# A change to a kernel

A Trainium2 kernel in Tile for eight cores. Each change is traced through the code before it is run; then its result is given, and at the end why.

## The inputs

From the reference program:

~~~python
kernel_name = 'mk_conv_seq_d1_conv_nchw256_70c581'
~~~

The reference program's inputs, by name, type and shape, before any split over the cores:

~~~text
x: bfloat16 [8, 256, 160, 160]
L0_conv_fusion_w: bfloat16 [256, 1024]
L0_conv_fusion_b: bfloat16 [256]
L0_conv_bn1_g: bfloat16 [256]
L0_conv_bn1_b: bfloat16 [256]
L0_conv_bn1_m: bfloat16 [256]
L0_conv_bn1_v: bfloat16 [256]
L0_conv_sa_w: bfloat16 [1, 2, 7, 7]
L0_conv_ca_w1: bfloat16 [16, 256]
L0_conv_ca_w2: bfloat16 [256, 16]
L0_conv_proj_w: bfloat16 [1024, 256]
L0_conv_proj_b: bfloat16 [1024]
L0_conv_bn2_g: bfloat16 [1024]
L0_conv_bn2_b: bfloat16 [1024]
L0_conv_bn2_m: bfloat16 [1024]
L0_conv_bn2_v: bfloat16 [1024]
~~~

## The kernel

This version passes the check below.

~~~python
import numpy as np
import concourse.bass as bass
from concourse import mybir
from concourse.expressions import smax, smin
from concourse.libnrt import (
    PhysicalAddress,
    get_dma_mask_from_physical,
    logical_to_physical_core_id,
)
BF = mybir.dt.bfloat16
F32 = mybir.dt.float32
ALU = mybir.AluOpType
ACTF = mybir.ActivationFunctionType
AX = mybir.AxisListType
POOL = mybir.EngineType.Pool
PE, DVE, ACT, SP = (mybir.EngineType.PE, mybir.EngineType.DVE, mybir.EngineType.Activation, mybir.EngineType.SP)
NIMG = 8
NB = 4
NX = 3
CRED = 2
EPS = 1e-5
def input_shard_spec():
    return {}
def kernel(tc, ins, outs):
    nc = tc.nc
    out = outs[0]
    x = ins["x"]
    pre = "L0_conv_"
    pid = nc.sync.partition_id()
    pid_a = nc.scalar.partition_id()
    groups = [list(range(8))]
    table = np.zeros((8, 80, 16), np.float32)
    for r in range(8):
        for j in range(16):
            if 0 <= 10 * r - 3 + j < 80:
                table[r, :, j] = 1.0
    mask_d = nc.inline_tensor(table, name="rowmask")
    from contextlib import ExitStack
    with ExitStack() as es:
        cp = es.enter_context(tc.sbuf_pool(name="const", bufs=1))
        rp = es.enter_context(tc.sbuf_pool(name="recv", bufs=1))
        ps = es.enter_context(tc.psum_pool(name="ps", bufs=2))
        ps1 = es.enter_context(tc.psum_pool(name="ps1", bufs=1))
        recvs = [rp.tile([128, 7, 1600], BF, name=f"recv{i}") for i in range(NB)]
        ev_t = rp.tile([128, 8, 128], F32, name="ev")
        xms = [rp.tile([128, 2, 20, 160], BF, name=f"xm{i}") for i in range(NX)]
        xh = rp.tile([128, 2, 12, 160], BF, name="xh")
        def load_x(b, eng, p):
            xv = x[b].rearrange("(t p) h w -> p t h w", p=128)
            eng.dma_start(out=xms[b % NX][:], in_=xv[:, :, bass.ds(p * 20, 20), :])
        def load_h(b, eng, p):
            xv = x[b].rearrange("(t p) h w -> p t h w", p=128)
            eng.dma_start(out=xh[:, :, 0:6], in_=xv[:, :, bass.ds(smax(p * 20 - 6, 0), 6), :])
            eng.dma_start(out=xh[:, :, 6:12], in_=xv[:, :, bass.ds(smin(p * 20 + 20, 154), 6), :])
        es_setup = ExitStack()
        sp = es_setup.enter_context(tc.sbuf_pool(name="setup", bufs=1))
        fw = sp.tile([128, 2, 4, 256], BF, name="fw")
        nc.scalar.dma_start(out=fw[:], in_=ins[pre + "fusion_w"].rearrange("(o p) (s c) -> p o s c", p=128, s=4))
        load_x(0, nc.sync, pid)
        load_h(0, nc.sync, pid)
        bnr = sp.tile([50, 128], BF, name="bnr")
        for i, n in enumerate(["fusion_b", "bn1_g", "bn1_b", "bn1_m", "bn1_v"]):
            nc.scalar.dma_start(out=bnr[2 * i : 2 * i + 2, :], in_=ins[pre + n].rearrange("(k p) -> k p", p=128))
        for i, n in enumerate(["proj_b", "bn2_g", "bn2_b", "bn2_m", "bn2_v"]):
            nc.scalar.dma_start(out=bnr[10 + 8 * i : 18 + 8 * i, :], in_=ins[pre + n].rearrange("(k p) -> k p", p=128))
        sawT = sp.tile([7, 14], BF, name="sawT")
        nc.gpsimd.dma_start(out=sawT[:], in_=ins[pre + "sa_w"].rearrange("a m y x -> x (a m y)"))
        w1 = sp.tile([16, 256], BF, name="w1")
        nc.gpsimd.dma_start(out=w1[:], in_=ins[pre + "ca_w1"][:, :])
        w2 = sp.tile([128, 2, 16], BF, name="w2")
        nc.gpsimd.dma_start(out=w2[:], in_=ins[pre + "ca_w2"].rearrange("(o p) k -> p o k", p=128))
        mask = cp.tile([80, 16], F32, name="mask")
        nc.sync.dma_start(out=mask[:], in_=mask_d[bass.ds(pid, 1), :, :].rearrange("a p j -> (a p) j"))
        pw = sp.tile([128, 8, 256], BF, name="pw")
        nc.scalar.dma_start(out=pw[:], in_=ins[pre + "proj_w"].rearrange("(k p) c -> p k c", p=128))
        ones_f = sp.tile([128, 176], F32, name="ones_f")
        nc.vector.memset(ones_f[:], 1.0)
        id_f = cp.tile([128, 128], F32, name="id_f")
        nc.gpsimd.affine_select(out=id_f[:], in_=ones_f[:, :128], pattern=[[1, 128]], compare_op=ALU.is_equal,
                                fill=0.0, base=0, channel_multiplier=-1)
        id_b = cp.tile([128, 128], BF, name="id_b")
        nc.vector.tensor_copy(out=id_b[:], in_=id_f[:])
        idn_b = cp.tile([128, 128], BF, name="idn_b")
        nc.vector.tensor_scalar(out=idn_b[:], in0=id_f[:], scalar1=-1.0, scalar2=None, op0=ALU.mult)
        iw = sp.tile([7, 176], BF, name="iw")
        nc.gpsimd.affine_select(out=iw[:], in_=ones_f[0:7, :], pattern=[[1, 176]], compare_op=ALU.is_equal,
                                fill=0.0, base=-80, channel_multiplier=-1)
        mean_c = cp.tile([128, 1], BF, name="mean_c")
        nc.vector.memset(mean_c[:], 1.0 / 256.0)
        ones_b = cp.tile([80, 128], BF, name="ones_b")
        nc.vector.memset(ones_b[:], 1.0)
        sign = [[1, 1, 1, 1], [1, 1, -1, -1], [1, -1, 1, -1], [1, -1, -1, 1]]
        wT = cp.tile([128, 4, 2, 256], BF, name="wT")
        for ph in range(4):
            pt = ps.tile([128, 2, 2, 128], F32, name="pt", tag="mm")
            for ct in range(2):
                for ot in range(2):
                    for s in range(4):
                        nc.tensor.matmul(pt[:, ct, ot, :], lhsT=fw[:, ot, s, ct * 128 : (ct + 1) * 128],
                                         rhs=(id_b if sign[ph][s] > 0 else idn_b)[:],
                                         start=(s == 0), stop=(s == 3))
            nc.vector.tensor_copy(out=wT[:, ph].rearrange("p t o -> p (t o)"), in_=pt[:].rearrange("p a b c -> p (a b c)"))
        bnp = ps1.tile([128, 50], BF, name="bnp", tag="sm")
        nc.tensor.transpose(bnp[:], bnr[:], id_b[0:50, 0:50])
        vt = sp.tile([128, 50], F32, name="vt")
        nc.vector.tensor_copy(out=vt[:], in_=bnp[:])
        sc1 = cp.tile([128, 2], F32, name="sc1")
        bi1 = cp.tile([128, 2], F32, name="bi1")
        sc2 = cp.tile([128, 8], F32, name="sc2")
        bi2 = cp.tile([128, 8], F32, name="bi2")
        for (o, n, sc, bi, half_bias) in ((0, 2, sc1, bi1, 1.0), (10, 8, sc2, bi2, 0.5)):
            cols = [vt[:, o + i * n : o + (i + 1) * n] for i in range(5)]
            cb, g, be, m, v = cols
            sd_ = sp.tile([128, n], F32, name=f"sd{o}")
            nc.vector.tensor_scalar(out=sd_[:], in0=v, scalar1=EPS, scalar2=None, op0=ALU.add)
            nc.scalar.sqrt(out=sd_[:], in_=sd_[:])
            nc.vector.reciprocal(out=sd_[:], in_=sd_[:])
            inv = sp.tile([128, n], F32, name=f"inv{o}")
            nc.vector.tensor_tensor(out=inv[:], in0=g, in1=sd_[:], op=ALU.mult)
            nc.vector.tensor_scalar(out=sc[:], in0=inv[:], scalar1=0.5, scalar2=None, op0=ALU.mult)
            t = sp.tile([128, n], F32, name=f"bt{o}")
            nc.vector.tensor_tensor(out=t[:], in0=cb, in1=m, op=ALU.subtract)
            nc.vector.tensor_tensor(out=t[:], in0=t[:], in1=inv[:], op=ALU.mult)
            nc.vector.tensor_tensor(out=t[:], in0=t[:], in1=be, op=ALU.add)
            nc.vector.tensor_scalar(out=bi[:], in0=t[:], scalar1=half_bias, scalar2=None, op0=ALU.mult)
        band = cp.tile([80, 14, 80], BF, name="band")
        for c0 in range(0, 80, 32):
            n = min(32, 80 - c0)
            bp = ps.tile([80, 32, 14], F32, name="bp", tag="mm")
            for k in range(n):
                co = c0 + k
                nc.tensor.matmul(bp[:, k, :], lhsT=iw[:, 83 - co : 163 - co], rhs=sawT[:], start=True, stop=True)
            nc.vector.tensor_copy(out=band[:, :, c0 : c0 + n], in_=bp[:, :n, :].rearrange("p c m -> p m c"))
        w1T = cp.tile([128, 2, 16], F32, name="w1T")
        w2T = cp.tile([16, 256], F32, name="w2T")
        w1p = ps1.tile([128, 2, 16], BF, name="w1p", tag="sm")
        for t in range(2):
            nc.tensor.transpose(w1p[:, t, :], w1[:, t * 128 : (t + 1) * 128], id_b[0:16, 0:16])
        nc.vector.tensor_copy(out=w1T[:], in_=w1p[:])
        w2p = ps1.tile([16, 2, 128], BF, name="w2p", tag="sm")
        for t in range(2):
            nc.tensor.transpose(w2p[:, t, :], w2[:, t, :], id_b[:])
        nc.vector.tensor_copy(out=w2T[:], in_=w2p[:].rearrange("k t o -> k (t o)"))
        pwT = cp.tile([128, 2, 1024], BF, name="pwT")
        for ct in range(2):
            pp = ps.tile([128, 1024], BF, name="pp", tag="mm")
            for k in range(8):
                nc.tensor.transpose(pp[:, k * 128 : (k + 1) * 128], pw[:, k, ct * 128 : (ct + 1) * 128], id_b[:])
            nc.scalar.copy(out=pwT[:, ct, :], in_=pp[:])
        es_setup.close()
        wp = es.enter_context(tc.sbuf_pool(name="work", bufs=2, reuse_waits="tile"))
        w1p_ = es.enter_context(tc.sbuf_pool(name="work1", bufs=1, reuse_waits="tile"))
        w3p = es.enter_context(tc.sbuf_pool(name="work3", bufs=3, reuse_waits="tile"))
        cc = es.enter_context(tc.collective(
            replica_groups=groups, shared_outs=[r[:] for r in recvs] + [ev_t[:]], sems=2 * NB + NIMG))
        rs, cs, bs = cc.sems[:NB], cc.sems[NB : 2 * NB], cc.sems[2 * NB :]
        fused_, fh_, so_, st_, mean_, mx_, sd_t, sb_, stT_, pws_, rt_ = ({} for _ in range(11))
        cred_inc = {}
        def conv1x1(n, which, ot):
            if n not in fused_:
                fused_[n] = w1p_.tile([128, 2, 10, 80], BF, name="fused")
                fh_[n] = w1p_.tile([128, 2, 6, 80], BF, name="fh")
            src, r0, rows, dst, d0 = {"h": (xh, 0, 6, fh_[n], 0), 0: (xms[n % NX], 0, 5, fused_[n], 0),
                                      1: (xms[n % NX], 10, 5, fused_[n], 5)}[which]
            acc = ps.tile([128, rows, 80], F32, name="acc", tag="mm")
            for k in range(8):
                ph, ct = k // 2, k % 2
                dy, dx = ph // 2, ph % 2
                nc.tensor.matmul(
                    acc[:], lhsT=wT[:, ph, ct, ot * 128 : (ot + 1) * 128],
                    rhs=src[:, ct, r0 + dy : r0 + 2 * rows : 2, dx::2],
                    start=(k == 0), stop=(k == 7))
            nc.scalar.activation(out=dst[:, ot, d0 : d0 + rows, :], in_=acc[:], func=ACTF.Relu,
                                 scale=sc1[:, ot : ot + 1], bias=bi1[:, ot : ot + 1])
        def row(n, j, ot):
            if j < 3:
                return fh_[n][:, ot, j, :]
            if j >= 13:
                return fh_[n][:, ot, j - 10, :]
            return fused_[n][:, ot, j - 3, :]
        def pool_rows(n, g):
            if g == 0:
                mean_[n] = ps1.tile([80, 16], F32, name="mean_p", tag="sm")
                mx_[n] = wp.tile([80, 16], F32, name="mx")
            tr = ps1.tile([80, 4, 2, 128], BF, name="tr")
            for k in range(4):
                for ot in range(2):
                    nc.tensor.transpose(tr[:, k, ot, :], row(n, 4 * g + k, ot), id_b[:])
            nc.vector.tensor_reduce(out=mx_[n][:, 4 * g : 4 * g + 4], in_=tr[:].rearrange("p k o c -> p k (o c)"),
                                    axis=AX.X, op=ALU.max)
            for j in range(4 * g, 4 * g + 4):
                for ot in range(2):
                    nc.tensor.matmul(mean_[n][:, j : j + 1], lhsT=row(n, j, ot), rhs=mean_c[:],
                                     start=(ot == 0), stop=(ot == 1))
        def conv7(n):
            mp = wp.tile([80, 2, 16], BF, name="mp")
            nc.vector.tensor_tensor(out=mp[:, 0, :], in0=mean_[n][:], in1=mask[:], op=ALU.mult)
            nc.vector.tensor_tensor(out=mp[:, 1, :], in0=mx_[n][:], in1=mask[:], op=ALU.mult)
            cv = ps1.tile([80, 10], F32, name="cv", tag="sm")
            for i in range(14):
                nc.tensor.matmul(cv[:], lhsT=band[:, i, :], rhs=mp[:, i // 7, i % 7 : i % 7 + 10],
                                 start=(i == 0), stop=(i == 13))
            sg = wp.tile([80, 10], F32, name="sg")
            nc.scalar.activation(out=sg[:], in_=cv[:], func=ACTF.Sigmoid)
            sd = w1p_.tile([80, 10, 80], BF, name="sd")
            nc.vector.tensor_tensor(out=sd[:], in0=id_b[0:80, 0:80].unsqueeze(1).to_broadcast([80, 10, 80]),
                                    in1=sg[:].unsqueeze(2).to_broadcast([80, 10, 80]), op=ALU.mult)
            sd_t[n] = sd
        def spatial(n):
            sb = ps.tile([128, 2, 512], F32, name="sb", tag="pair")
            for c in range(2):
                nc.tensor.matmul(sb[:, c, 0:400], lhsT=ones_b[:], rhs=sd_t[n][:, 5 * c : 5 * c + 5, :], start=True, stop=True)
            so = wp.tile([128, 2, 800], BF, name="so")
            st = wp.tile([128, 4], F32, name="st")
            for ot in range(2):
                nc.vector.scalar_tensor_tensor(
                    out=so[:, ot].rearrange("p (a b) -> p a b", a=2),
                    in0=fused_[n][:, ot].rearrange("p (a r) w -> p a (r w)", a=2), scalar=1.0,
                    in1=sb[:, :, 0:400], op0=ALU.mult, op1=ALU.mult, accum_out=st[:, ot : ot + 1])
            nc.vector.tensor_reduce(out=st[:, 2:4], in_=so[:], axis=AX.X, op=ALU.max)
            so_[n], st_[n] = so, st
        def stats(n):
            stp = ps1.tile([4, 128], F32, name="stp", tag="sm")
            nc.tensor.transpose(stp[:], st_[n][:], id_f[:])
            stT = wp.tile([4, 128], F32, name="stT")
            nc.vector.tensor_copy(out=stT[:], in_=stp[:])
            p0 = 32 * (n % 4)
            ev = ev_t[p0 : p0 + 4]
            inc = cc.remote_dma_broadcast_einops(ev, stT[:], remote_sem=bs[n], repeat="R p c -> S p R c")
            cc.wait_inc(bs[n], inc, acquire=[ev])
        def channel0(n):
            p0 = 32 * (n % 4)
            rt = ps.tile([128, 8, 4], F32, name="rt", tag="mm")
            for r in range(8):
                nc.tensor.transpose(rt[:, r, :], ev_t[p0 : p0 + 4, r, :], id_f[p0 : p0 + 4, p0 : p0 + 4])
            pv = wp.tile([128, 2, 2], F32, name="pv")
            nc.vector.tensor_reduce(out=pv[:, :, 0], in_=rt[:, :, 0:2].rearrange("p r k -> p k r"), axis=AX.X, op=ALU.add)
            nc.vector.tensor_reduce(out=pv[:, :, 1], in_=rt[:, :, 2:4].rearrange("p r k -> p k r"), axis=AX.X, op=ALU.max)
            nc.vector.tensor_scalar(out=pv[:, :, 0], in0=pv[:, :, 0], scalar1=1.0 / 6400.0, scalar2=None, op0=ALU.mult)
            rt_[n] = pv
        def channel1(n):
            pv = rt_[n]
            hpz = ps.tile([16, 2], F32, name="hpz", tag="mm")
            for t in range(2):
                nc.tensor.matmul(hpz[:], lhsT=w1T[:, t, :], rhs=pv[:, t, :], start=(t == 0), stop=(t == 1))
            hr = wp.tile([16, 2], F32, name="hr")
            hs = wp.tile([16, 1], F32, name="hs")
            nc.scalar.activation(out=hr[:], in_=hpz[:], func=ACTF.Relu, accum_out=hs[:])
            rt_[n] = hs
        def channel2(n):
            cm_p = ps.tile([128, 2], F32, name="cm_p", tag="mm")
            for t in range(2):
                nc.tensor.matmul(cm_p[:, t : t + 1], lhsT=w2T[:, t * 128 : (t + 1) * 128], rhs=rt_[n][:], start=True, stop=True)
            chm = wp.tile([128, 2], F32, name="chm")
            nc.scalar.activation(out=chm[:], in_=cm_p[:], func=ACTF.Sigmoid)
            w = wp.tile([128, 2, 1024], BF, name="pws")
            for t in range(2):
                nc.vector.tensor_scalar(out=w[:, t, :], in0=pwT[:, t, :], scalar1=chm[:, t : t + 1], scalar2=None, op0=ALU.mult)
            pws_[n] = w
        def send(q, mine):
            recv = recvs[q % NB]
            for arm in tc.SwitchCoreId([POOL], n=128):
                rank = arm.logical % 8
                base = arm.logical - rank
                if rank:
                    dst = logical_to_physical_core_id(base)
                    pa = PhysicalAddress.from_phys(dst)
                    mask_ = get_dma_mask_from_physical(arm.pa.phys, dst)
                    if q >= NB:
                        cc.wait_inc(cs[q % NB], CRED, block_collective=True)
                    cc.remote_dma(recv[:, rank - 1], mine, remote_sem=rs[q % NB], pid=pa.pnc,
                                  routing_id=pa.rid, dma_engine_mask=mask_)
                else:
                    if q == 0:
                        cc.wait_entry_barrier(synchronizes=[r[:] for r in recvs])
                    if q >= NB:
                        sig = cc.remote_sem_update_broadcast(cs[q % NB], release=[recv[:]])
                        assert sig.ins.remote_sem_inc() == 8 * CRED, sig.ins.remote_sem_inc()
                        cc.wait_inc(cs[q % NB], CRED, acquire=[recv[:]])
                    tot = sum(bin(get_dma_mask_from_physical(logical_to_physical_core_id(base + r), arm.pa.phys)).count("1")
                              for r in range(1, 8))
                    cc.wait_inc(rs[q % NB], tot, acquire=[recv[:]])
        prs, tus, obs, pps = {}, {}, {}, {}
        def proj(b, u, s):
            c, t = u // 2, u % 2
            so, w = so_[b], pws_[b]
            if s == 0:
                prs[b, u] = wp.tile([128, 2, 2, 400], BF, name="pr")
            pr = prs[b, u]
            acc = ps.tile([128, 400], F32, name="acc", tag="mm")
            for ct in range(2):
                nc.tensor.matmul(acc[:], lhsT=w[:, ct, s * 256 + t * 128 : s * 256 + t * 128 + 128],
                                 rhs=so[:, ct, c * 400 : (c + 1) * 400], start=(ct == 0), stop=(ct == 1))
            k = s * 2 + t
            nc.scalar.activation(out=pr[:, s // 2, s % 2, :], in_=acc[:], func=ACTF.Relu,
                                 scale=sc2[:, k : k + 1], bias=bi2[:, k : k + 1])
        def butterfly(b, u):
            pr = prs[b, u]
            tu = wp.tile([128, 2, 2, 400], BF, name="tu")
            nc.vector.tensor_tensor(out=tu[:, 0], in0=pr[:, :, 0], in1=pr[:, :, 1], op=ALU.add)
            nc.vector.tensor_tensor(out=tu[:, 1], in0=pr[:, :, 0], in1=pr[:, :, 1], op=ALU.subtract)
            tus[b, u] = tu
        def idwt(b, u, dy, dx):
            c, t = u // 2, u % 2
            tu, m = tus[b, u], xms[b % NX]
            if dy == 0 and dx == 0:
                obs[b, u] = w3p.tile([128, 1600], BF, name="obt")
            if dx == 0:
                pps[b, u] = ps.tile([128, 2, 512], F32, name="pr2", tag="pair")
            o4 = obs[b, u][:].rearrange("p (r y c z) -> p r y c z", r=5, y=2, z=2)
            x4 = m[:, t, 10 * c : 10 * c + 10, :].rearrange("p (r y) (c z) -> p r y c z", y=2, z=2)
            pr2 = pps[b, u]
            nc.tensor.matmul(pr2[:, dx, 0:400], lhsT=id_b[:], rhs=tu[:, dy, 0, :], start=True, stop=False)
            nc.tensor.matmul(pr2[:, dx, 0:400], lhsT=(idn_b if dx else id_b)[:], rhs=tu[:, dy, 1, :],
                             start=False, stop=(dy == 0))
            if dy:
                nc.tensor.matmul(pr2[:, dx, 0:400], lhsT=id_b[:], rhs=x4[:, :, dy, :, dx], start=False, stop=True)
            if dx:
                pv = pr2[:, :, 0:400].rearrange("p z (r c) -> p r c z", r=5)
                if dy:
                    nc.scalar.copy(out=o4[:, :, dy], in_=pv)
                else:
                    nc.vector.tensor_tensor(out=o4[:, :, dy], in0=pv, in1=x4[:, :, dy], op=ALU.add)
        def emit(b, u):
            c, t = u // 2, u % 2
            q = b * 4 + u
            ob = obs[b, u]
            send(q, ob[:])
            ov = out[b, t * 128 : (t + 1) * 128].rearrange("p (r h y) w -> p r h (y w)", r=8, h=2)
            recv, last = recvs[q % NB], recvs[(q - 1) % NB]
            with tc.If(pid == 0):
                if q:
                    nc.sync.clobber_nop([nc.sync.lower_ap(last[:, 0:4])])
                nc.sync.dma_start(out=ov[:, 0, c], in_=ob[:])
                nc.sync.dma_start(out=ov[:, 1:5, c], in_=recv[:, 0:4])
                if q:
                    nc.sync.clobber_nop([nc.sync.lower_ap(last[:, 4:7])])
                nc.sync.dma_start(out=ov[:, 5:8, c], in_=recv[:, 4:7])
        def P(b, u):
            return [lambda s=s: (proj(b, u, s), s == 3 and butterfly(b, u)) for s in range(4)]
        def I(b, u):
            return [lambda dy=dy, dx=dx: (idwt(b, u, dy, dx), dy and dx and emit(b, u))
                    for dy in range(2) for dx in range(2)]
        def A(n, lo=0, hi=6):
            if n >= NIMG:
                return []
            steps = [(w, ot) for w in ("h", 0, 1) for ot in range(2)]
            return [lambda w=w, ot=ot: conv1x1(n, w, ot) for w, ot in steps[lo:hi]]
        def T(n, lo=0, hi=4):
            return [lambda g=g: pool_rows(n, g) for g in range(lo, hi)] if n < NIMG else []
        def F(n, *fs):
            return [lambda f=f: f(n) for f in fs] if n < NIMG else []
        def run(*streams):
            todo = sorted(((i + 0.5) / len(s), k, f) for k, s in enumerate(streams) for i, f in enumerate(s))                 if False else [(i + 0.5, len(s), k, f) for k, s in enumerate(streams) for i, f in enumerate(s)]
            for _, _, _, f in sorted(todo, key=lambda e: (e[0] / e[1], e[2])):
                f()
        with tc.manual_schedule(engines={PE, DVE, ACT, SP}):
            run(A(0))
            load_x(1, nc.scalar, pid_a)
            load_h(1, nc.scalar, pid_a)
            run(T(0))
            run(F(0, conv7))
            load_x(2, nc.scalar, pid_a)
            run(F(0, spatial, stats))
            run(A(1, 0, 4))
            load_h(2, nc.scalar, pid_a)
            run(F(0, channel0), A(1, 4, 5), F(0, channel1), A(1, 5, 6), F(0, channel2))
            for b in range(NIMG):
                n, m = b + 1, b + 2
                run(P(b, 0), T(n) if b == 0 else F(n, conv7))
                if b == 0:
                    run(F(n, conv7))
                if b and m < NIMG:
                    load_x(m, nc.scalar, pid_a)
                run(P(b, 1), I(b, 0), F(n, spatial))
                if b and m < NIMG:
                    load_h(m, nc.scalar, pid_a)
                run(F(n, stats), P(b, 2), I(b, 1), A(m, 0, 4))
                run(P(b, 3), I(b, 2), A(m, 4, 6))
                run(T(m, 0, 1))
                run(I(b, 3))
                run(F(n, channel0), T(m, 1, 2), F(n, channel1), T(m, 2, 3), F(n, channel2), T(m, 3, 4))
~~~

## The check

Each version is built for the chip and then run in the instruction-level simulator with its race detector on. The run must end, and the outputs must be finite and agree with the reference within bounds. A version can fail by a data race, a semaphore race, a deadlock, NaN or inf, wrong values, a read of memory that it has not written, or a refusal by the build. The simulator fills memory that was never written with NaN and refuses most reads of bytes that still belong to an earlier tile. Tile gives a tile its slot at its first write; tiles of one tag take their slots in the order in which the code first writes them, while other ready work may be reordered; a deadlock over slots is found when the kernel is built.

## Change 1, to the kernel above

~~~diff
--- before.py
+++ after.py
@@ -27,7 +27,6 @@
     x = ins["x"]
     pre = "L0_conv_"
     pid = nc.sync.partition_id()
-    pid_a = nc.scalar.partition_id()
     groups = [list(range(8))]
     table = np.zeros((8, 80, 16), np.float32)
     for r in range(8):
@@ -39,56 +38,73 @@
     with ExitStack() as es:
         cp = es.enter_context(tc.sbuf_pool(name="const", bufs=1))
         rp = es.enter_context(tc.sbuf_pool(name="recv", bufs=1))
-        ps = es.enter_context(tc.psum_pool(name="ps", bufs=2))
+        ps = es.enter_context(tc.psum_pool(name="ps", bufs=4))
         ps1 = es.enter_context(tc.psum_pool(name="ps1", bufs=1))
+        wp = es.enter_context(tc.sbuf_pool(name="work", bufs=2, reuse_waits="tile"))
+        w1p_ = es.enter_context(tc.sbuf_pool(name="work1", bufs=1, reuse_waits="tile"))
         recvs = [rp.tile([128, 7, 1600], BF, name=f"recv{i}") for i in range(NB)]
         ev_t = rp.tile([128, 8, 128], F32, name="ev")
         xms = [rp.tile([128, 2, 20, 160], BF, name=f"xm{i}") for i in range(NX)]
         xh = rp.tile([128, 2, 12, 160], BF, name="xh")
-        def load_x(b, eng, p):
-            xv = x[b].rearrange("(t p) h w -> p t h w", p=128)
-            eng.dma_start(out=xms[b % NX][:], in_=xv[:, :, bass.ds(p * 20, 20), :])
-        def load_h(b, eng, p):
-            xv = x[b].rearrange("(t p) h w -> p t h w", p=128)
-            eng.dma_start(out=xh[:, :, 0:6], in_=xv[:, :, bass.ds(smax(p * 20 - 6, 0), 6), :])
-            eng.dma_start(out=xh[:, :, 6:12], in_=xv[:, :, bass.ds(smin(p * 20 + 20, 154), 6), :])
+        cc = es.enter_context(tc.collective(
+            replica_groups=groups, shared_outs=[r[:] for r in recvs + xms] + [ev_t[:], xh[:]],
+            sems=2 * NB + 4 + NIMG))
+        rs, cs = cc.sems[:NB], cc.sems[NB : 2 * NB]
+        xs, xc = cc.sems[2 * NB : 2 * NB + 2], cc.sems[2 * NB + 2 : 2 * NB + 4]
+        bs = cc.sems[2 * NB + 4 :]
+        def xview(b):
+            return x[b].rearrange("(t p) h w -> p t h w", p=128)
+        def load_x(b):
+            nc.sync.dma_start(out=xms[b % NX][:], in_=xview(b)[:, :, bass.ds(pid * 20, 20), :])
+        def load_h(b):
+            nc.sync.dma_start(out=xh[:, :, 0:6], in_=xview(b)[:, :, bass.ds(smax(pid * 20 - 6, 0), 6), :])
+            nc.sync.dma_start(out=xh[:, :, 6:12], in_=xview(b)[:, :, bass.ds(smin(pid * 20 + 20, 154), 6), :])
         es_setup = ExitStack()
         sp = es_setup.enter_context(tc.sbuf_pool(name="setup", bufs=1))
+        es_man = ExitStack()
+        es.enter_context(tc.manual_schedule(engines={PE, DVE, ACT, SP}))
         fw = sp.tile([128, 2, 4, 256], BF, name="fw")
         nc.scalar.dma_start(out=fw[:], in_=ins[pre + "fusion_w"].rearrange("(o p) (s c) -> p o s c", p=128, s=4))
-        load_x(0, nc.sync, pid)
-        load_h(0, nc.sync, pid)
-        bnr = sp.tile([50, 128], BF, name="bnr")
+        bnr1 = sp.tile([10, 128], BF, name="bnr1")
+        bnr2 = sp.tile([40, 128], BF, name="bnr2")
         for i, n in enumerate(["fusion_b", "bn1_g", "bn1_b", "bn1_m", "bn1_v"]):
-            nc.scalar.dma_start(out=bnr[2 * i : 2 * i + 2, :], in_=ins[pre + n].rearrange("(k p) -> k p", p=128))
-        for i, n in enumerate(["proj_b", "bn2_g", "bn2_b", "bn2_m", "bn2_v"]):
-            nc.scalar.dma_start(out=bnr[10 + 8 * i : 18 + 8 * i, :], in_=ins[pre + n].rearrange("(k p) -> k p", p=128))
+            nc.sync.dma_start(out=bnr1[2 * i : 2 * i + 2, :], in_=ins[pre + n].rearrange("(k p) -> k p", p=128))
+        load_x(0)
+        load_h(0)
+        mask = cp.tile([80, 16], F32, name="mask")
+        nc.sync.dma_start(out=mask[:], in_=mask_d[bass.ds(pid, 1), :, :].rearrange("a p j -> (a p) j"))
         sawT = sp.tile([7, 14], BF, name="sawT")
         nc.gpsimd.dma_start(out=sawT[:], in_=ins[pre + "sa_w"].rearrange("a m y x -> x (a m y)"))
         w1 = sp.tile([16, 256], BF, name="w1")
         nc.gpsimd.dma_start(out=w1[:], in_=ins[pre + "ca_w1"][:, :])
         w2 = sp.tile([128, 2, 16], BF, name="w2")
         nc.gpsimd.dma_start(out=w2[:], in_=ins[pre + "ca_w2"].rearrange("(o p) k -> p o k", p=128))
-        mask = cp.tile([80, 16], F32, name="mask")
-        nc.sync.dma_start(out=mask[:], in_=mask_d[bass.ds(pid, 1), :, :].rearrange("a p j -> (a p) j"))
+        for i, n in enumerate(["proj_b", "bn2_g", "bn2_b", "bn2_m", "bn2_v"]):
+            nc.gpsimd.dma_start(out=bnr2[8 * i : 8 * i + 8, :], in_=ins[pre + n].rearrange("(k p) -> k p", p=128))
         pw = sp.tile([128, 8, 256], BF, name="pw")
-        nc.scalar.dma_start(out=pw[:], in_=ins[pre + "proj_w"].rearrange("(k p) c -> p k c", p=128))
+        nc.sync.dma_start(out=pw[:], in_=ins[pre + "proj_w"].rearrange("(k p) c -> p k c", p=128))
+        load_x(1)
+        ones_b = cp.tile([128, 128], BF, name="ones_b")
+        nc.vector.memset(ones_b[:], 1.0)
         ones_f = sp.tile([128, 176], F32, name="ones_f")
         nc.vector.memset(ones_f[:], 1.0)
+        sq0 = sp.tile([128, 1], F32, name="sq0")
+        nc.scalar.sqrt(out=sq0[:], in_=ones_f[:, 0:1])
         id_f = cp.tile([128, 128], F32, name="id_f")
         nc.gpsimd.affine_select(out=id_f[:], in_=ones_f[:, :128], pattern=[[1, 128]], compare_op=ALU.is_equal,
                                 fill=0.0, base=0, channel_multiplier=-1)
         id_b = cp.tile([128, 128], BF, name="id_b")
         nc.vector.tensor_copy(out=id_b[:], in_=id_f[:])
-        idn_b = cp.tile([128, 128], BF, name="idn_b")
+        idn_b = sp.tile([128, 128], BF, name="idn_b")
         nc.vector.tensor_scalar(out=idn_b[:], in0=id_f[:], scalar1=-1.0, scalar2=None, op0=ALU.mult)
         iw = sp.tile([7, 176], BF, name="iw")
         nc.gpsimd.affine_select(out=iw[:], in_=ones_f[0:7, :], pattern=[[1, 176]], compare_op=ALU.is_equal,
                                 fill=0.0, base=-80, channel_multiplier=-1)
         mean_c = cp.tile([128, 1], BF, name="mean_c")
         nc.vector.memset(mean_c[:], 1.0 / 256.0)
-        ones_b = cp.tile([80, 128], BF, name="ones_b")
-        nc.vector.memset(ones_b[:], 1.0)
+        warm = ps.tile([128, 128], F32, name="warm", tag="mm")
+        for _ in range(36):
+            nc.tensor.matmul(warm[:], lhsT=ones_b[:], rhs=ones_b[:], start=True, stop=True)
         sign = [[1, 1, 1, 1], [1, 1, -1, -1], [1, -1, 1, -1], [1, -1, -1, 1]]
         wT = cp.tile([128, 4, 2, 256], BF, name="wT")
         for ph in range(4):
@@ -100,66 +116,59 @@
                                          rhs=(id_b if sign[ph][s] > 0 else idn_b)[:],
                                          start=(s == 0), stop=(s == 3))
             nc.vector.tensor_copy(out=wT[:, ph].rearrange("p t o -> p (t o)"), in_=pt[:].rearrange("p a b c -> p (a b c)"))
-        bnp = ps1.tile([128, 50], BF, name="bnp", tag="sm")
-        nc.tensor.transpose(bnp[:], bnr[:], id_b[0:50, 0:50])
-        vt = sp.tile([128, 50], F32, name="vt")
-        nc.vector.tensor_copy(out=vt[:], in_=bnp[:])
         sc1 = cp.tile([128, 2], F32, name="sc1")
         bi1 = cp.tile([128, 2], F32, name="bi1")
         sc2 = cp.tile([128, 8], F32, name="sc2")
         bi2 = cp.tile([128, 8], F32, name="bi2")
-        for (o, n, sc, bi, half_bias) in ((0, 2, sc1, bi1, 1.0), (10, 8, sc2, bi2, 0.5)):
-            cols = [vt[:, o + i * n : o + (i + 1) * n] for i in range(5)]
-            cb, g, be, m, v = cols
-            sd_ = sp.tile([128, n], F32, name=f"sd{o}")
+        def batchnorm(rows, n, sc, bi, half_bias):
+            bnp = ps1.tile([128, 5 * n], BF, name="bnp", tag="sm")
+            nc.tensor.transpose(bnp[:], rows[:], id_b[0 : 5 * n, 0 : 5 * n])
+            vt = sp.tile([128, 5 * n], F32, name=f"vt{n}")
+            nc.vector.tensor_copy(out=vt[:], in_=bnp[:])
+            cb, g, be, m, v = [vt[:, i * n : (i + 1) * n] for i in range(5)]
+            sd_ = sp.tile([128, n], F32, name=f"sd{n}")
             nc.vector.tensor_scalar(out=sd_[:], in0=v, scalar1=EPS, scalar2=None, op0=ALU.add)
             nc.scalar.sqrt(out=sd_[:], in_=sd_[:])
+            t = sp.tile([128, n], F32, name=f"bt{n}")
+            nc.vector.tensor_tensor(out=t[:], in0=cb, in1=m, op=ALU.subtract)
             nc.vector.reciprocal(out=sd_[:], in_=sd_[:])
-            inv = sp.tile([128, n], F32, name=f"inv{o}")
+            inv = sp.tile([128, n], F32, name=f"inv{n}")
             nc.vector.tensor_tensor(out=inv[:], in0=g, in1=sd_[:], op=ALU.mult)
             nc.vector.tensor_scalar(out=sc[:], in0=inv[:], scalar1=0.5, scalar2=None, op0=ALU.mult)
-            t = sp.tile([128, n], F32, name=f"bt{o}")
-            nc.vector.tensor_tensor(out=t[:], in0=cb, in1=m, op=ALU.subtract)
             nc.vector.tensor_tensor(out=t[:], in0=t[:], in1=inv[:], op=ALU.mult)
             nc.vector.tensor_tensor(out=t[:], in0=t[:], in1=be, op=ALU.add)
             nc.vector.tensor_scalar(out=bi[:], in0=t[:], scalar1=half_bias, scalar2=None, op0=ALU.mult)
         band = cp.tile([80, 14, 80], BF, name="band")
-        for c0 in range(0, 80, 32):
+        def band_part(c0):
             n = min(32, 80 - c0)
             bp = ps.tile([80, 32, 14], F32, name="bp", tag="mm")
             for k in range(n):
                 co = c0 + k
                 nc.tensor.matmul(bp[:, k, :], lhsT=iw[:, 83 - co : 163 - co], rhs=sawT[:], start=True, stop=True)
-            nc.vector.tensor_copy(out=band[:, :, c0 : c0 + n], in_=bp[:, :n, :].rearrange("p c m -> p m c"))
+            nc.scalar.copy(out=band[:, :, c0 : c0 + n], in_=bp[:, :n, :].rearrange("p c m -> p m c"))
         w1T = cp.tile([128, 2, 16], F32, name="w1T")
         w2T = cp.tile([16, 256], F32, name="w2T")
-        w1p = ps1.tile([128, 2, 16], BF, name="w1p", tag="sm")
-        for t in range(2):
-            nc.tensor.transpose(w1p[:, t, :], w1[:, t * 128 : (t + 1) * 128], id_b[0:16, 0:16])
-        nc.vector.tensor_copy(out=w1T[:], in_=w1p[:])
-        w2p = ps1.tile([16, 2, 128], BF, name="w2p", tag="sm")
-        for t in range(2):
-            nc.tensor.transpose(w2p[:, t, :], w2[:, t, :], id_b[:])
-        nc.vector.tensor_copy(out=w2T[:], in_=w2p[:].rearrange("k t o -> k (t o)"))
         pwT = cp.tile([128, 2, 1024], BF, name="pwT")
-        for ct in range(2):
+        def mlp_weights():
+            w1p = ps1.tile([128, 2, 16], BF, name="w1p", tag="sm")
+            for t in range(2):
+                nc.tensor.transpose(w1p[:, t, :], w1[:, t * 128 : (t + 1) * 128], id_b[0:16, 0:16])
+            nc.scalar.copy(out=w1T[:], in_=w1p[:])
+            w2p = ps1.tile([16, 2, 128], BF, name="w2p", tag="sm")
+            for t in range(2):
+                nc.tensor.transpose(w2p[:, t, :], w2[:, t, :], id_b[:])
+            nc.scalar.copy(out=w2T[:], in_=w2p[:].rearrange("k t o -> k (t o)"))
+        def proj_weights(ct):
             pp = ps.tile([128, 1024], BF, name="pp", tag="mm")
             for k in range(8):
                 nc.tensor.transpose(pp[:, k * 128 : (k + 1) * 128], pw[:, k, ct * 128 : (ct + 1) * 128], id_b[:])
             nc.scalar.copy(out=pwT[:, ct, :], in_=pp[:])
-        es_setup.close()
-        wp = es.enter_context(tc.sbuf_pool(name="work", bufs=2, reuse_waits="tile"))
-        w1p_ = es.enter_context(tc.sbuf_pool(name="work1", bufs=1, reuse_waits="tile"))
-        w3p = es.enter_context(tc.sbuf_pool(name="work3", bufs=3, reuse_waits="tile"))
-        cc = es.enter_context(tc.collective(
-            replica_groups=groups, shared_outs=[r[:] for r in recvs] + [ev_t[:]], sems=2 * NB + NIMG))
-        rs, cs, bs = cc.sems[:NB], cc.sems[NB : 2 * NB], cc.sems[2 * NB :]
-        fused_, fh_, so_, st_, mean_, mx_, sd_t, sb_, stT_, pws_, rt_ = ({} for _ in range(11))
-        cred_inc = {}
+        fused_, fh_, fm_, so_, st_, mean_, mx_, sd_t, sts_, pws_, rt_ = ({} for _ in range(11))
         def conv1x1(n, which, ot):
             if n not in fused_:
                 fused_[n] = w1p_.tile([128, 2, 10, 80], BF, name="fused")
                 fh_[n] = w1p_.tile([128, 2, 6, 80], BF, name="fh")
+                fm_[n] = w1p_.tile([128, 16, 80], BF, name="fm")
             src, r0, rows, dst, d0 = {"h": (xh, 0, 6, fh_[n], 0), 0: (xms[n % NX], 0, 5, fused_[n], 0),
                                       1: (xms[n % NX], 10, 5, fused_[n], 5)}[which]
             acc = ps.tile([128, rows, 80], F32, name="acc", tag="mm")
@@ -172,6 +181,10 @@
                     start=(k == 0), stop=(k == 7))
             nc.scalar.activation(out=dst[:, ot, d0 : d0 + rows, :], in_=acc[:], func=ACTF.Relu,
                                  scale=sc1[:, ot : ot + 1], bias=bi1[:, ot : ot + 1])
+        def halves_max(n, which):
+            for dst, src in {"h": ((slice(0, 3), fh_[n][:, :, 0:3]), (slice(13, 16), fh_[n][:, :, 3:6])),
+                             0: ((slice(3, 8), fused_[n][:, :, 0:5]),), 1: ((slice(8, 13), fused_[n][:, :, 5:10]),)}[which]:
+                nc.vector.tensor_tensor(out=fm_[n][:, dst, :], in0=src[:, 0], in1=src[:, 1], op=ALU.max)
         def row(n, j, ot):
             if j < 3:
                 return fh_[n][:, ot, j, :]
@@ -182,16 +195,14 @@
             if g == 0:
                 mean_[n] = ps1.tile([80, 16], F32, name="mean_p", tag="sm")
                 mx_[n] = wp.tile([80, 16], F32, name="mx")
-            tr = ps1.tile([80, 4, 2, 128], BF, name="tr")
-            for k in range(4):
-                for ot in range(2):
-                    nc.tensor.transpose(tr[:, k, ot, :], row(n, 4 * g + k, ot), id_b[:])
-            nc.vector.tensor_reduce(out=mx_[n][:, 4 * g : 4 * g + 4], in_=tr[:].rearrange("p k o c -> p k (o c)"),
-                                    axis=AX.X, op=ALU.max)
-            for j in range(4 * g, 4 * g + 4):
+            for j in range(8 * g, 8 * g + 8):
                 for ot in range(2):
                     nc.tensor.matmul(mean_[n][:, j : j + 1], lhsT=row(n, j, ot), rhs=mean_c[:],
                                      start=(ot == 0), stop=(ot == 1))
+            tr = ps1.tile([80, 8, 128], BF, name="tr")
+            for k in range(8):
+                nc.tensor.transpose(tr[:, k, :], fm_[n][:, 8 * g + k, :], id_b[:])
+            nc.vector.tensor_reduce(out=mx_[n][:, 8 * g : 8 * g + 8], in_=tr[:], axis=AX.X, op=ALU.max)
         def conv7(n):
             mp = wp.tile([80, 2, 16], BF, name="mp")
             nc.vector.tensor_tensor(out=mp[:, 0, :], in0=mean_[n][:], in1=mask[:], op=ALU.mult)
@@ -203,13 +214,14 @@
             sg = wp.tile([80, 10], F32, name="sg")
             nc.scalar.activation(out=sg[:], in_=cv[:], func=ACTF.Sigmoid)
             sd = w1p_.tile([80, 10, 80], BF, name="sd")
-            nc.vector.tensor_tensor(out=sd[:], in0=id_b[0:80, 0:80].unsqueeze(1).to_broadcast([80, 10, 80]),
-                                    in1=sg[:].unsqueeze(2).to_broadcast([80, 10, 80]), op=ALU.mult)
+            for c in range(2):
+                nc.vector.tensor_tensor(out=sd[:, 5 * c : 5 * c + 5], in0=id_b[0:80, 0:80].unsqueeze(1).to_broadcast([80, 5, 80]),
+                                        in1=sg[:, 5 * c : 5 * c + 5].unsqueeze(2).to_broadcast([80, 5, 80]), op=ALU.mult)
             sd_t[n] = sd
         def spatial(n):
-            sb = ps.tile([128, 2, 512], F32, name="sb", tag="pair")
+            sb = ps1.tile([128, 2, 512], F32, name="sb", tag="pair")
             for c in range(2):
-                nc.tensor.matmul(sb[:, c, 0:400], lhsT=ones_b[:], rhs=sd_t[n][:, 5 * c : 5 * c + 5, :], start=True, stop=True)
+                nc.tensor.matmul(sb[:, c, 0:400], lhsT=ones_b[0:80, :], rhs=sd_t[n][:, 5 * c : 5 * c + 5, :], start=True, stop=True)
             so = wp.tile([128, 2, 800], BF, name="so")
             st = wp.tile([128, 4], F32, name="st")
             for ot in range(2):
@@ -217,16 +229,20 @@
                     out=so[:, ot].rearrange("p (a b) -> p a b", a=2),
                     in0=fused_[n][:, ot].rearrange("p (a r) w -> p a (r w)", a=2), scalar=1.0,
                     in1=sb[:, :, 0:400], op0=ALU.mult, op1=ALU.mult, accum_out=st[:, ot : ot + 1])
-            nc.vector.tensor_reduce(out=st[:, 2:4], in_=so[:], axis=AX.X, op=ALU.max)
+            hm = w1p_.tile([128, 2, 400], BF, name="hm")
+            nc.vector.tensor_tensor(out=hm[:], in0=so[:, :, 0:400], in1=so[:, :, 400:800], op=ALU.max)
+            nc.vector.tensor_reduce(out=st[:, 2:4], in_=hm[:], axis=AX.X, op=ALU.max)
             so_[n], st_[n] = so, st
-        def stats(n):
+        def stats0(n):
             stp = ps1.tile([4, 128], F32, name="stp", tag="sm")
             nc.tensor.transpose(stp[:], st_[n][:], id_f[:])
             stT = wp.tile([4, 128], F32, name="stT")
             nc.vector.tensor_copy(out=stT[:], in_=stp[:])
+            sts_[n] = stT
+        def stats1(n):
             p0 = 32 * (n % 4)
             ev = ev_t[p0 : p0 + 4]
-            inc = cc.remote_dma_broadcast_einops(ev, stT[:], remote_sem=bs[n], repeat="R p c -> S p R c")
+            inc = cc.remote_dma_broadcast_einops(ev, sts_[n][:], remote_sem=bs[n], repeat="R p c -> S p R c")
             cc.wait_inc(bs[n], inc, acquire=[ev])
         def channel0(n):
             p0 = 32 * (n % 4)
@@ -257,30 +273,49 @@
             for t in range(2):
                 nc.vector.tensor_scalar(out=w[:, t, :], in0=pwT[:, t, :], scalar1=chm[:, t : t + 1], scalar2=None, op0=ALU.mult)
             pws_[n] = w
+        def to_rank0(arm):
+            dst = logical_to_physical_core_id(arm.logical - arm.logical % 8)
+            pa = PhysicalAddress.from_phys(dst)
+            return dict(pid=pa.pnc, routing_id=pa.rid, dma_engine_mask=get_dma_mask_from_physical(arm.pa.phys, dst))
+        def engines_from(arm, r):
+            src = logical_to_physical_core_id(arm.logical - arm.logical % 8 + r)
+            return bin(get_dma_mask_from_physical(src, arm.pa.phys)).count("1")
+        def credit(sem, aps):
+            sig = cc.remote_sem_update_broadcast(sem, release=aps)
+            assert sig.ins.remote_sem_inc() == 8 * CRED
+            cc.wait_inc(sem, CRED, acquire=aps)
         def send(q, mine):
             recv = recvs[q % NB]
             for arm in tc.SwitchCoreId([POOL], n=128):
                 rank = arm.logical % 8
-                base = arm.logical - rank
                 if rank:
-                    dst = logical_to_physical_core_id(base)
-                    pa = PhysicalAddress.from_phys(dst)
-                    mask_ = get_dma_mask_from_physical(arm.pa.phys, dst)
                     if q >= NB:
                         cc.wait_inc(cs[q % NB], CRED, block_collective=True)
-                    cc.remote_dma(recv[:, rank - 1], mine, remote_sem=rs[q % NB], pid=pa.pnc,
-                                  routing_id=pa.rid, dma_engine_mask=mask_)
+                    cc.remote_dma(recv[:, rank - 1], mine, remote_sem=rs[q % NB], **to_rank0(arm))
                 else:
-                    if q == 0:
-                        cc.wait_entry_barrier(synchronizes=[r[:] for r in recvs])
                     if q >= NB:
-                        sig = cc.remote_sem_update_broadcast(cs[q % NB], release=[recv[:]])
-                        assert sig.ins.remote_sem_inc() == 8 * CRED, sig.ins.remote_sem_inc()
-                        cc.wait_inc(cs[q % NB], CRED, acquire=[recv[:]])
-                    tot = sum(bin(get_dma_mask_from_physical(logical_to_physical_core_id(base + r), arm.pa.phys)).count("1")
-                              for r in range(1, 8))
-                    cc.wait_inc(rs[q % NB], tot, acquire=[recv[:]])
-        prs, tus, obs, pps = {}, {}, {}, {}
+                        credit(cs[q % NB], [recv[:]])
+                    cc.wait_inc(rs[q % NB], sum(engines_from(arm, r) for r in range(1, 8)), acquire=[recv[:]])
+        def load_next(m):
+            fx = fxp.tile([128, 2, 4, 160], BF, name="fx")
+            with tc.If(pid > 0):
+                nc.sync.dma_start(out=fx[:], in_=xview(m)[:, :, bass.ds(smax(pid * 4 - 4, 0), 4), :])
+                load_h(m)
+                load_x(m)
+            fx_[m] = fx
+        def forward(m):
+            xm, fx = xms[m % NX], fx_[m]
+            for arm in tc.SwitchCoreId([POOL], n=128):
+                rank = arm.logical % 8
+                if rank:
+                    cc.wait_inc(xc[m % 2], CRED, block_collective=True)
+                    o, i = (xm[:, :, 4 * rank - 4 : 4 * rank, :], fx[:]) if rank < 6 else (
+                        (xh[:, :, 6:10, :], fx[:]) if rank == 6 else (xh[:, :, 10:12, :], fx[:, :, 0:2, :]))
+                    cc.remote_dma(o, i, remote_sem=xs[m % 2], **to_rank0(arm))
+                else:
+                    credit(xc[m % 2], [xm[:], xh[:]])
+                    cc.wait_inc(xs[m % 2], sum(engines_from(arm, r) for r in range(1, 8)), acquire=[xm[:], xh[:]])
+        prs, obs, fx_ = {}, {}, {}
         def proj(b, u, s):
             c, t = u // 2, u % 2
             so, w = so_[b], pws_[b]
@@ -294,33 +329,22 @@
             k = s * 2 + t
             nc.scalar.activation(out=pr[:, s // 2, s % 2, :], in_=acc[:], func=ACTF.Relu,
                                  scale=sc2[:, k : k + 1], bias=bi2[:, k : k + 1])
-        def butterfly(b, u):
-            pr = prs[b, u]
-            tu = wp.tile([128, 2, 2, 400], BF, name="tu")
+        def idwt(b, u):
+            c, t = u // 2, u % 2
+            pr, m = prs[b, u], xms[b % NX]
+            tu = w1p_.tile([128, 2, 2, 400], BF, name="tu")
+            vv = w1p_.tile([128, 2, 2, 400], BF, name="vv")
             nc.vector.tensor_tensor(out=tu[:, 0], in0=pr[:, :, 0], in1=pr[:, :, 1], op=ALU.add)
             nc.vector.tensor_tensor(out=tu[:, 1], in0=pr[:, :, 0], in1=pr[:, :, 1], op=ALU.subtract)
-            tus[b, u] = tu
-        def idwt(b, u, dy, dx):
-            c, t = u // 2, u % 2
-            tu, m = tus[b, u], xms[b % NX]
-            if dy == 0 and dx == 0:
-                obs[b, u] = w3p.tile([128, 1600], BF, name="obt")
-            if dx == 0:
-                pps[b, u] = ps.tile([128, 2, 512], F32, name="pr2", tag="pair")
-            o4 = obs[b, u][:].rearrange("p (r y c z) -> p r y c z", r=5, y=2, z=2)
+            nc.vector.tensor_tensor(out=vv[:, :, 0], in0=tu[:, :, 0], in1=tu[:, :, 1], op=ALU.add)
+            nc.vector.tensor_tensor(out=vv[:, :, 1], in0=tu[:, :, 0], in1=tu[:, :, 1], op=ALU.subtract)
+            ob = op.tile([128, 1600], BF, name="obt")
+            o4 = ob[:].rearrange("p (r y c z) -> p r y c z", r=5, y=2, z=2)
             x4 = m[:, t, 10 * c : 10 * c + 10, :].rearrange("p (r y) (c z) -> p r y c z", y=2, z=2)
-            pr2 = pps[b, u]
-            nc.tensor.matmul(pr2[:, dx, 0:400], lhsT=id_b[:], rhs=tu[:, dy, 0, :], start=True, stop=False)
-            nc.tensor.matmul(pr2[:, dx, 0:400], lhsT=(idn_b if dx else id_b)[:], rhs=tu[:, dy, 1, :],
-                             start=False, stop=(dy == 0))
-            if dy:
-                nc.tensor.matmul(pr2[:, dx, 0:400], lhsT=id_b[:], rhs=x4[:, :, dy, :, dx], start=False, stop=True)
-            if dx:
-                pv = pr2[:, :, 0:400].rearrange("p z (r c) -> p r c z", r=5)
-                if dy:
-                    nc.scalar.copy(out=o4[:, :, dy], in_=pv)
-                else:
-                    nc.vector.tensor_tensor(out=o4[:, :, dy], in0=pv, in1=x4[:, :, dy], op=ALU.add)
+            for dy in range(2):
+                nc.vector.tensor_tensor(out=o4[:, :, dy], in0=vv[:, dy].rearrange("p z (r c) -> p r c z", r=5),
+                                        in1=x4[:, :, dy], op=ALU.add)
+            obs[b, u] = ob
         def emit(b, u):
             c, t = u // 2, u % 2
             q = b * 4 + u
@@ -337,46 +361,106 @@
                     nc.sync.clobber_nop([nc.sync.lower_ap(last[:, 4:7])])
                 nc.sync.dma_start(out=ov[:, 5:8, c], in_=recv[:, 4:7])
         def P(b, u):
-            return [lambda s=s: (proj(b, u, s), s == 3 and butterfly(b, u)) for s in range(4)]
-        def I(b, u):
-            return [lambda dy=dy, dx=dx: (idwt(b, u, dy, dx), dy and dx and emit(b, u))
-                    for dy in range(2) for dx in range(2)]
-        def A(n, lo=0, hi=6):
-            if n >= NIMG:
-                return []
-            steps = [(w, ot) for w in ("h", 0, 1) for ot in range(2)]
-            return [lambda w=w, ot=ot: conv1x1(n, w, ot) for w, ot in steps[lo:hi]]
-        def T(n, lo=0, hi=4):
-            return [lambda g=g: pool_rows(n, g) for g in range(lo, hi)] if n < NIMG else []
-        def F(n, *fs):
-            return [lambda f=f: f(n) for f in fs] if n < NIMG else []
+            return [lambda s=s: proj(b, u, s) for s in range(4)]
+        def A(n, *which):
+            return [lambda w=w, ot=ot: conv1x1(n, w, ot) for w in which for ot in range(2)] if n < NIMG else []
+        def F(n, f, *args):
+            if n < NIMG:
+                f(n, *args)
         def run(*streams):
-            todo = sorted(((i + 0.5) / len(s), k, f) for k, s in enumerate(streams) for i, f in enumerate(s))                 if False else [(i + 0.5, len(s), k, f) for k, s in enumerate(streams) for i, f in enumerate(s)]
-            for _, _, _, f in sorted(todo, key=lambda e: (e[0] / e[1], e[2])):
+            todo = [((i + 0.5) / len(s), k, f) for k, s in enumerate(streams) for i, f in enumerate(s)]
+            for _, _, f in sorted(todo, key=lambda e: e[:2]):
                 f()
-        with tc.manual_schedule(engines={PE, DVE, ACT, SP}):
-            run(A(0))
-            load_x(1, nc.scalar, pid_a)
-            load_h(1, nc.scalar, pid_a)
-            run(T(0))
-            run(F(0, conv7))
-            load_x(2, nc.scalar, pid_a)
-            run(F(0, spatial, stats))
-            run(A(1, 0, 4))
-            load_h(2, nc.scalar, pid_a)
-            run(F(0, channel0), A(1, 4, 5), F(0, channel1), A(1, 5, 6), F(0, channel2))
-            for b in range(NIMG):
-                n, m = b + 1, b + 2
-                run(P(b, 0), T(n) if b == 0 else F(n, conv7))
-                if b == 0:
-                    run(F(n, conv7))
-                if b and m < NIMG:
-                    load_x(m, nc.scalar, pid_a)
-                run(P(b, 1), I(b, 0), F(n, spatial))
-                if b and m < NIMG:
-                    load_h(m, nc.scalar, pid_a)
-                run(F(n, stats), P(b, 2), I(b, 1), A(m, 0, 4))
-                run(P(b, 3), I(b, 2), A(m, 4, 6))
-                run(T(m, 0, 1))
-                run(I(b, 3))
-                run(F(n, channel0), T(m, 1, 2), F(n, channel1), T(m, 2, 3), F(n, channel2), T(m, 3, 4))
+        batchnorm(bnr1, 2, sc1, bi1, 1.0)
+        sg0 = sp.tile([128, 1], F32, name="sg0")
+        run(A(0, 0))
+        halves_max(0, 0)
+        run(A(0, "h"))
+        halves_max(0, "h")
+        load_h(1)
+        batchnorm(bnr2, 8, sc2, bi2, 0.5)
+        nc.scalar.activation(out=sg0[:], in_=ones_f[:, 0:1], func=ACTF.Sigmoid)
+        pool_rows(0, 0)
+        run(A(0, 1))
+        halves_max(0, 1)
+        for c0 in (0, 32, 64):
+            band_part(c0)
+        pool_rows(0, 1)
+        mlp_weights()
+        conv7(0)
+        proj_weights(0)
+        proj_weights(1)
+        spatial(0)
+        stats0(0)
+        stats1(0)
+        es_setup.close()
+        op = es.enter_context(tc.sbuf_pool(name="ob", bufs=3, reuse_waits="tile"))
+        fxp = es.enter_context(tc.sbuf_pool(name="fx", bufs=1, reuse_waits="tile"))
+        run(A(1, "h"))
+        load_h(2)
+        load_x(2)
+        run(A(1, 0)[:1])
+        channel0(0)
+        channel1(0)
+        channel2(0)
+        run(P(0, 0))
+        run(A(1, 0)[1:])
+        idwt(0, 0)
+        emit(0, 0)
+        run(P(0, 1), A(1, 1))
+        halves_max(1, "h")
+        halves_max(1, 0)
+        idwt(0, 1)
+        emit(0, 1)
+        halves_max(1, 1)
+        pool_rows(1, 0)
+        pool_rows(1, 1)
+        run(P(0, 2))
+        conv7(1)
+        idwt(0, 2)
+        emit(0, 2)
+        run(P(0, 3))
+        spatial(1)
+        stats0(1)
+        idwt(0, 3)
+        stats1(1)
+        emit(0, 3)
+        run(A(2, "h", 0, 1))
+        for w in ("h", 0, 1):
+            halves_max(2, w)
+        pool_rows(2, 0)
+        channel0(1)
+        channel1(1)
+        channel2(1)
+        pool_rows(2, 1)
+        conv7(2)
+        for b in range(1, NIMG):
+            n, m = b + 1, b + 2
+            if m < NIMG:
+                load_next(m)
+            F(n, spatial)
+            run(P(b, 0))
+            F(n, stats0)
+            idwt(b, 0)
+            emit(b, 0)
+            if m < NIMG:
+                forward(m)
+            F(n, stats1)
+            run(P(b, 1))
+            idwt(b, 1)
+            emit(b, 1)
+            run(P(b, 2), A(m, "h", 0))
+            idwt(b, 2)
+            emit(b, 2)
+            F(m, halves_max, "h")
+            F(m, halves_max, 0)
+            F(m, pool_rows, 0)
+            run(P(b, 3), A(m, 1))
+            F(m, halves_max, 1)
+            F(n, channel0)
+            F(m, pool_rows, 1)
+            F(n, channel1)
+            F(n, channel2)
+            idwt(b, 3)
+            emit(b, 3)
+            F(m, conv7)
~~~

### Trace

1. The diff in order.
   - `pid_a` goes; x loads move to SP.
   - `ps` goes to bufs=4; `wp` and `w1p_` open early; `cc` opens early with xms and xh as shared outputs and 20 semaphores.
   - `bnr` splits in two; `idn_b` moves to setup; `ones_b` grows to 128 partitions; `sq0` and `warm` are added.
   - batchnorm, band, MLP and proj weights become functions; some copies move to ACT.
   - `fm` and `halves_max` are added; `pool_rows` has two groups of 8.
   - `sb` moves to `ps1`; `hm` is added; stats splits in two.
   - `wait_entry_barrier` goes; `load_next` and `forward` are added (`xs`, `xc`, `fx`).
   - idwt moves from PE to DVE with `vv`; the schedule is rewritten.

2. PSUM banks. Tag `mm`: `pt` is 2048 B, `pp` 1024 x 2 = 2048, `acc` at most 6 x 80 x 4 = 1920, `bp` 1792: one bank each, four slots. `ps1`: `sm` one, `tr` 8 x 128 x 2 = 2048 one, `pair` 4096 two. The total is 4+1+1+2 = 8, exactly the PSUM skill page's eight banks.

3. SBUF per partition. recv pool: 4 x 22400 + 4096 + 3 x 12800 + 7680 = 139776. const is about 12.8 KB, work about 2 x 11.3 KB. work1 is 3200+1920+2560+1600+1600+3200+3200 = 17280. Setup, about 11.5 KB, is closed before `op` (9600) and `fx` (2560) open. The peak is near 205,000 B against about 212,992 in the Trainium skill's SBUF page; it fits.

4. Single slot of `sm`. `pool_rows(0, 0)` opens `mean_p`, yet `mlp_weights()` asks for `w1p` on the same slot before `conv7(0)` reads the mean. Is this a cycle? `w1p`'s transpose on PE waits for the DVE read `in0=mean_[n][:]`. Earlier DVE work needs `halves_max(0, 1)` and the reduce of `tr`, whose PE and ACT producers all precede `w1p`. The mask comes from SP, early. No DVE operation before the mean read needs `w1p`, since its copies are on ACT. So DVE releases the slot, then `w1p`, `w2p` and `cv` follow in code order. Elsewhere (`pool_rows(2,0)` to `conv7(2)`, and the loop tail) no `sm` tile intervenes. There is no cycle in the engine orders.

5. Other one-slot tiles. `fused` of m is first written in `A(m, "h", 0)`, after `F(n, spatial)` has read image n; image 1 follows `spatial(0)`, image 2 follows `spatial(1)`. `sd` of m comes in `conv7(m)`, after `spatial(n)`. `fm` is consumed by `pool_rows` before the next image. `so` has two slots: at b=1 `spatial(2)` takes that of image 0, finished at `P(0, 3)`. `tu` and `vv` live within one `idwt`.

6. Setup lifetimes. `idn_b` is now used only for `wT`; `pw`, `iw` and `sawT` are read before `es_setup.close()`. `bnr1` has 5 x 2 rows and `bnr2` 5 x 8, both filled by their DMA loops, and `id_b[0:5n, 0:5n]` matches. `warm` reads `ones_b`, memset before it.

7. `pool_rows`. Group 0 reads fm rows 0–7: "h" fills 0–2 and which=0 fills 3–7. Group 1 reads 8–15: which=1 fills 8–12 and "h" fills 13–15. Each call follows its `halves_max` calls. Mean columns open a start/stop pair one at a time, so the bank-wide clear of `first_mm` interrupts no open group.

8. idwt arithmetic. `tu[:, dy]` carries the sum or difference of the second index; `vv[:, dy, dx]` is `tu[dy,0]` plus or minus `tu[dy,1]`, as the old identity matmuls made. The view "p z (r c) -> p r c z" matches `o4[:, :, dy]` and `x4[:, :, dy]`. An extra bf16 rounding is a small relative error. All operands are SBUF and have equal shapes. `spatial` keeps one PSUM input; `hm` is the elementwise maximum of the two halves, giving the same max.

9. `forward`. Ranks 1–5 hold rows 4r-4..4r-1 and fill rank 0's xm rows 0–19. Rank 6 holds 20–23 into xh 6–9; rank 7 holds 24–27 and sends two rows into xh 10–11. That equals rank 0's lower halo, rows 20–25. Who writes rank 0's xh 0–5? `load_h(2)` left finite rows there, and the mask zeros j = 0..2 for r=0, so stale rows do not matter.

10. Overwrite order for m=3 at b=1: xms[0] was last read by `idwt(0, 3)` and xh by `A(2, "h")`, both written earlier. `credit(xc[m % 2], [xm[:], xh[:]])` releases after those reads on rank 0, and senders wait `CRED` before writing. `acquire=[xm[:], xh[:]]` precedes `A(3, "h", 0)`. `fx` has one slot; `load_next(4)` must follow the remote read of m=3's `fx`.

11. Semaphore reuse: xc[1] serves m=3, 5, 7. Rank 0 gives m=5's credit only after the xs[1] wait for m=3 on the same Pool stream; that wait needs all seven senders, each past its m=3 credit wait. xs[1] therefore cannot mix rounds. Counts come from engine masks, not row counts, so rank 7's shorter transfer does not change the sum.

12. Pool order at b: `emit(b,0)`, `forward(m)`, `stats1(n)`, later emits, alike on all cores. A sender blocked on xc needs rank 0's earlier send, which needs that sender's earlier send, already issued. SP places `load_next` before the emits, and its waits point to the previous iteration. No cycle appears.

13. `ev` reuse: `stats1(n+4)` on one core follows the wait for all cores' `stats1(n+3)`, each fed by `stats0` after `channel0(n)` on PE. The old slot is read by then.

14. Removed `cc.wait_entry_barrier(synchronizes=...)`. Could a peer write recv before rank 0 enters, or rank 0 wait too early? That line stood only in rank 0's arm; sending arms never called it, so sender protection was not there. All cores now pass `stats1(0)`, a full exchange with `wait_inc(bs[n], inc, ...)`, before `send(0)` on Pool. recv is never written locally, and `wait_inc(rs..., acquire=[recv[:]])` precedes the reads. Whether the builder demands the explicit call is not printed; the lines show no unordered access.

15. Weighing: no certain fault emerged. The riskiest new access is the remote write into rank 0's xm and xh, closed by the `xc` credit and `xs` acquire. The residual risks are the removed barrier and the interleaved `sm` slot. The forecast is a pass.

Verdict before the run: it passes the check (chance of passing: 69 in 100).

### Result

The version was refused by the build.

~~~text
AssertionError: expected contiguous dims after the partition dim: ap=[[3840, 128], [1920, 2], [160, 4], [1, 160]]
~~~

## Trying a fix

The printed pattern is `xh[:, :, 6:10, :]`, rank 6's destination in the new `forward`. A partition of `xh` holds 2 x 12 x 160 = 3840 elements; the two channel halves lie 1920 apart, while four rows cover 4 x 160 = 640, so a gap follows the first half. The refusal asks for no gap after the partition dimension. The same slip stands in rank 7's `xh[:, :, 10:12, :]` (320 of 1920) and in ranks 1 to 5's slices of `xm` (640 of 3200); that rank 6 is named first is likely the order in which arms are handled. The old sends went to `recv[:, rank - 1]`, one run of 1600. A repair has to give each transfer one run per partition. Sending each half separately does so in place, without a landing tile and copy. Each sender then raises `xs` twice, so rank 0 must count twice the engines.

~~~diff
--- before.py
+++ after.py
@@ -312,8 +312,9 @@
                     o, i = (xm[:, :, 4 * rank - 4 : 4 * rank, :], fx[:]) if rank < 6 else (
                         (xh[:, :, 6:10, :], fx[:]) if rank == 6 else (xh[:, :, 10:12, :], fx[:, :, 0:2, :]))
-                    cc.remote_dma(o, i, remote_sem=xs[m % 2], **to_rank0(arm))
+                    for t in range(2):
+                        cc.remote_dma(o[:, t], i[:, t], remote_sem=xs[m % 2], **to_rank0(arm))
                 else:
                     credit(xc[m % 2], [xm[:], xh[:]])
-                    cc.wait_inc(xs[m % 2], sum(engines_from(arm, r) for r in range(1, 8)), acquire=[xm[:], xh[:]])
+                    cc.wait_inc(xs[m % 2], 2 * sum(engines_from(arm, r) for r in range(1, 8)), acquire=[xm[:], xh[:]])
         prs, obs, fx_ = {}, {}, {}
         def proj(b, u, s):
~~~

With `t` fixed, rows of 160 follow each other without a gap in `xm`, `xh` and `fx`, also for rank 7's two rows. Fourteen transfers now raise `xs`, matched by the doubled total, and one `xc` credit still precedes both transfers of a sender. No space is added. What remains is a fault that the refusal hid, in the removed entry barrier or the shared `xm` and `xh` buffers; a pass is somewhat more likely. Chance of passing: 64 in 100.

The patched version passed the check.

The run confirms that half-by-half transfers are accepted and that the doubled `xs` total agrees with them; it does not show why rank 6's slice was named first, and the patched version was not run on a chip. The patch cures the fault for the check and keeps `forward`, giving up only the single transfer per sender. The split and the doubled count were tested together. The try's list omits rank 7's split source, `fx[:, :, 0:2, :]`, which `i[:, t]` mends too.

## Why change 1 failed

The deciding rule comes from the message: an SBUF slice that `cc.remote_dma` is given must be one contiguous run after the partition dim. The message names no call; its match with a slice used only in `forward` is the evidence. That slice is a destination; that a source is held to the same rule is likely, but the runs do not show it, since the patch makes both contiguous. Before the change the call met only single runs, `recv[:, rank - 1]` and `mine`, while `xm` and `xh` were filled by plain `dma_start` on each core.

On a chip. The build refuses this version, so no program exists and nothing reaches a chip.

The trace in hindsight. Step 9 went wrong. It checked that "Rank 6 holds 20–23 into xh 6–9" names the right rows, and took it for granted that the slices were legal `remote_dma` operands. Rank 7's source `fx[:, :, 0:2, :]` is split as well: step 640, runs of 320.

Step 11 ordered rounds by rank 0's `xs` wait "on the same Pool stream", and step 14 let cores "pass" `stats1(0)`. Step 13 leaned on such a wait too. By default `cc.wait_inc` executes nothing: this core's later accesses to the `acquire=` buffers wait for the count. The conclusions hold, but the order comes through data: `acquire=[xm[:], xh[:]]` with `release=aps` on the shared `xh` for step 11, and `ob`, which depends on `ev`, for step 14. For step 13, `channel0(n+3)` reads the acquired `ev` on PE before the transpose of `stats0(n+4)`, which feeds `stats1(n+4)`.

Step 10 left the reuse of `fx` open, and step 15 kept the removed `cc.wait_entry_barrier` call as a residual risk. The patched version changes neither the slot nor the barrier, and it passed.

To carry over. When a change sends new slices through `cc.remote_dma`, write out each source's and destination's steps and counts from the tile's shape, and check that everything after the partition dim is one contiguous run.
